# A change to a kernel

A Trainium2 kernel in raw Bass. Each change is traced through the code before it is run; then its result is given, and at the end why.

## The inputs

From the reference program:

~~~python
kernel_name = 'mk_rec_standalone_d1_rec_r8_745814'
_drawn_inputs = setup_inputs
def setup_inputs(seed: int=0):
    np.random.seed(seed)
    _w = jnp.asarray
    def _rec_inputs():
        import jax
        import jax.numpy as jnp
        _rk = jax.random.key(seed)
        r_x0 = -0.000292821 + 1.00034 * jax.random.normal(jax.random.fold_in(_rk, 1), (512, 32, 64), jnp.float32)
        return r_x0
    r_x0 = _rec_inputs()
    def _L0_rec_setup():
        import jax, jax.numpy as jnp
        import numpy as np
        B, M, D = (256, 32, 64)
        SIZES = (128, 128, 128)
        def _cin(x0, Ws, bs):
            h = x0
            outs = []
            n = len(Ws)
            for i in range(n):
                H = h.shape[1]
                Wk = Ws[i].reshape(Ws[i].shape[0], H, M)
                xk = jax.nn.relu(jnp.einsum('bhd,bmd,ohm->bod', h, x0, Wk) + bs[i][None, :, None])
                if i != n - 1:
                    half = xk.shape[1] // 2
                    outs.append(xk[:, :half])
                    h = xk[:, half:]
                else:
                    outs.append(xk)
            return jnp.concatenate([o.sum(axis=-1) for o in outs], axis=1)
        key = jax.random.key(seed)
        ks = jax.random.split(key, 7)
        x0 = jax.random.normal(ks[0], (B, M, D), dtype=jnp.float32)
        inp = {'x0': x0}
        prev = M
        for i, s in enumerate(SIZES):
            inp[f'W{i + 1}'] = jax.random.normal(ks[1 + 2 * i], (s, prev * M), dtype=jnp.float32) * 0.05
            inp[f'b{i + 1}'] = jnp.zeros((s,), dtype=jnp.float32)
            prev = s // 2 if i != len(SIZES) - 1 else s
        return inp
    _L0_rec_all = _L0_rec_setup()
    _L0_rec_in = {k: v for k, v in _L0_rec_all.items() if k in ('W1', 'b1', 'W2', 'b2', 'W3', 'b3')}
    del _L0_rec_all
    return {'r_x0': r_x0, 'L0_rec_W1': _L0_rec_in['W1'], 'L0_rec_b1': _L0_rec_in['b1'], 'L0_rec_W2': _L0_rec_in['W2'], 'L0_rec_b2': _L0_rec_in['b2'], 'L0_rec_W3': _L0_rec_in['W3'], 'L0_rec_b3': _L0_rec_in['b3']}
def setup_inputs(seed=0):
    import zlib
    import numpy as np
    out = dict(_drawn_inputs(seed))
    spreads = {'L0_rec_b1': (0.0, 0.34), 'L0_rec_b2': (0.0, 0.398), 'L0_rec_b3': (0.0, 0.358)}
    factors = {}
    for name, (base, spread) in spreads.items():
        noise = np.random.default_rng([zlib.crc32(name.encode()), seed]).standard_normal(out[name].shape)
        drawn = base * np.exp(spread * noise) if base else spread * noise
        out[name] = jnp.asarray(drawn.astype(out[name].dtype))
    for name, factor in factors.items():
        out[name] = (out[name] * factor).astype(out[name].dtype)
    return out
~~~

## The kernel

This version passes the check below. Lines that stand in the diff are not repeated here, as marked.

~~~python
import concourse.bass as bass
from concourse import mybir
from contextlib import ExitStack
import numpy as np
B, M, D = 512, 32, 64
HID, OUT = 64, 128
TOK = B * D
T = 512
BT = T // D
TILES = TOK // T
BLK = 32
# ... lines 12 to 69 stand in the diff
        WF = sb("WF", [128, 2, G, OUT])
        WH = sb("WH", [128, 2, NS, G, OUT], f32r)
        WL = sb("WL", [128, 2, NS, G, OUT], f32r)
        bias_sb = sb("bias_sb", [128, 3])
# ... lines 74 to 185 stand in the diff
            dve.wait_ge(w1t_loaded, 16)
# ... lines 187 to 428 stand in the diff
    f = {k: np.asarray(v) for k, v in inputs.items()}
    hrow, xrow = shift_rows()
    x = f["r_x0"].transpose(1, 0, 2).reshape(M, TOK)
    xpad = np.concatenate([x, x], axis=0)
    w = f["L0_rec_W1"].reshape(OUT, M, M)
    w1 = w[:, hrow, xrow[:, :C1]].transpose(1, 2, 0)
    w1t = w[:, xrow[:, :G], hrow].transpose(1, 2, 0)
    upper_first = np.r_[HID:OUT, 0:HID]
# ... lines 437 to 444 stand in the diff
        "bias": np.stack([f["L0_rec_b1"], f["L0_rec_b2"][upper_first], f["L0_rec_b3"]], axis=1),
        "ident": np.eye(128, dtype=x.dtype),
    }
    arrays = {"in_" + k: np.ascontiguousarray(v) for k, v in arrays.items()}
    nc = bacc.Bacc("TRN2", target_bir_lowering=False, num_devices=1)
    args = [nc.dram_tensor(k, v.shape, mybir.dt.from_np(v.dtype), kind="ExternalInput").ap() for k, v in arrays.items()]
    args.append(nc.dram_tensor("out", (B, 2 * OUT), mybir.dt.float32, kind="ExternalOutput").ap())
    cin_kernel(nc, *args)
    return run_bass_kernel_spmd(nc, [arrays], core_ids=[0]).results[0]["out"]
~~~

## The check

Each version is built for the chip and then run in the instruction-level simulator with its race detector on. The run must end, and the outputs must be finite and agree with the reference within bounds. A version can fail by a data race, a semaphore race, a deadlock, NaN or inf, wrong values, a read of memory that it has not written, or a refusal by the build. The simulator fills memory that was never written with NaN and refuses most reads of bytes that still belong to an earlier tile.

## Change 1, to the kernel above

~~~diff
--- before.py
+++ after.py
@@ -12,58 +12,34 @@
 NB = 128 // BLK
 XC = M // NB
 C1 = 5
-SUMMED = range(1, 13)
-C23 = 2 * XC
 G = 4
-JG = G // 2
-Q = C23 // G
+Q = 4
 PLAIN = 2
-SPLIT = [0, 1, 3]
-BY_POOL = {1: [0, 1], 2: [0, 3]}
-BY_DVE = {1: [3], 2: [1]}
+SPLIT = (0, 1, 3)
+NS = len(SPLIT)
 XSLOTS, WSLOTS, SSLOTS = 4, 2, 3
-XP_SLOT = [0, 1, 2, 0, 1, 2, 0, 1]
-FIRST, LAST = 4, TILES
-ADDS = {
-    "wide": (1, 1, 1),
-    "split": (0, len(SPLIT), len(SPLIT)),
-    "pool": (0, len(BY_POOL[1]), len(BY_POOL[2])),
-    "dve": (0, len(BY_DVE[1]), len(BY_DVE[2])),
-    "xp": (0, Q, Q),
-}
+BLOCKS = B // 128
 def shift_rows():
     p = np.arange(128)
     s = NB * np.arange(XC)[None, :] + (p // BLK)[:, None]
     return (p % BLK)[:, None], ((p % BLK)[:, None] + s) % M
-class Step:
-    def __init__(self, i, at):
-        self.i, self.at = i, at
-        self.in_loop = not isinstance(i, int)
-    def earlier(self, steps):
-        return Step(self.i - steps, self.at - steps)
-    def has(self, layer):
-        return self.in_loop or 0 <= self.at - layer < TILES
-    def tile(self, layer):
-        return self.i - layer
-    def before(self, what):
-        adds = ADDS[what]
-        if self.in_loop:
-            per, less = sum(adds), sum(n * layer for layer, n in enumerate(adds))
-            return self.i * per - less, self.at * per - less
-        n = sum(adds[layer] * (0 <= k - layer < TILES) for k in range(self.at) for layer in range(3))
-        return n, n
-    def number(self, what, layer, k):
-        k += sum(ADDS[what][below] for below in range(layer) if self.has(below))
-        n, at = self.before(what)
-        return n + k, at + k
+def live(t):
+    return 0 <= t < TILES
+def wide_before(i, layer):
+    n = sum(live(k - l) for k in range(i) for l in range(3))
+    return n + sum(live(i - l) for l in range(layer))
+def split_before(i, layer, k):
+    n = NS * sum(live(s - l) for s in range(i) for l in (1, 2))
+    return n + NS * sum(live(i - l) for l in range(1, layer)) + k
 def cin_kernel(nc, xpad, w1, w1t, w2, w3, bias, ident_in, out):
     f32, f32r = mybir.dt.float32, mybir.dt.float32r
     ALU, ACT, AX = mybir.AluOpType, mybir.ActivationFunctionType, mybir.AxisListType
-    NS = len(SPLIT)
     ctx = ExitStack()
     with ctx:
         def sb(name, shape, dt=f32):
             return ctx.enter_context(nc.sbuf_tensor(name, shape, dt))
+        def ps(name, shape):
+            return ctx.enter_context(nc.psum_tensor(name, shape, f32))
         def sem(name):
             return ctx.enter_context(nc.semaphore(name))
         W1 = sb("W1", [128, C1, OUT])
@@ -74,112 +50,89 @@
         ident = sb("ident", [128, 128])
         X = sb("X", [128, XSLOTS, XC, T])
         XD = sb("XD", [128, 2, T])
-        H = [sb("H2", [128, 1, 2, T]), sb("H3", [128, 2, 2, T])]
+        H = [sb("H2", [128, 2, T]), sb("H3", [128, 2, T])]
         ZW = sb("ZW", [128, WSLOTS, G, T])
         ZN = sb("ZN", [128, T])
         ZS = sb("ZS", [128, SSLOTS, G, T])
         ZH = sb("ZH", [128, SSLOTS, G, T], f32r)
         ZL = sb("ZL", [128, SSLOTS, G, T], f32r)
-        SUMS = sb("SUMS", [128, 3, B])
+        R12 = sb("R12", [128, T])
+        R3 = sb("R3", [128, T])
+        S12 = sb("S12", [128, B + BT])
+        S3 = sb("S3", [128, B])
         W1T = ZW[:, 0, :, 0:OUT]
         WS = ZS[:, 0:2, 0:NS, :].rearrange("p w n (g o) -> p w n g o", g=G)
         OUTS = XD[:, :, :].rearrange("p a (b c) -> p (a b) c", b=2)
-        ACC = [ctx.enter_context(nc.psum_tensor(f"ACC{n}", [128, T], f32)) for n in range(2)]
-        XP = ctx.enter_context(nc.psum_tensor("XP", [128, 3, JG, T], f32))
-        TR = [XP[:, n // JG, n % JG, :] for n in range(B // 128)]
+        ACC = [ps(f"ACC{n}", [128, T]) for n in range(3)]
+        XDP = ps("XDP", [128, T])
+        HP = [ps("HP2", [128, 2, T]), ps("HP3", [128, 2, T])]
+        TR = [HP[0][:, 0, :], HP[0][:, 1, :], ACC[0][:, :], ACC[1][:, :]]
         w1_loaded, w1t_loaded = sem("w1_loaded"), sem("w1t_loaded")
         ws_loaded = [sem("ws_loaded2"), sem("ws_loaded3")]
         wf_loaded = [sem("wf_loaded2"), sem("wf_loaded3")]
         small_loaded = sem("small_loaded")
         w1_summed, w_high, w_low = sem("w1_summed"), sem("w_high"), sem("w_low")
+        cleared = sem("cleared")
         x_loaded = [sem(f"x_loaded{n}") for n in range(XSLOTS)]
         xd_loaded = [sem(f"xd_loaded{n}") for n in range(2)]
-        xp_ready = sem("xp_ready")
+        xd_copied = sem("xd_copied")
+        h_loaded = [sem("h_loaded2"), sem("h_loaded3")]
+        h_copied = [sem("h_copied2"), sem("h_copied3")]
         wide_ready, wide_used = sem("wide_ready"), sem("wide_used")
         narrow_ready, narrow_used = sem("narrow_ready"), sem("narrow_used")
-        prod_ready, high_ready = sem("prod_ready"), sem("high_ready")
-        low_by_pool, low_by_dve = sem("low_by_pool"), sem("low_by_dve")
-        split_used = sem("split_used")
+        prod_ready = sem("prod_ready")
+        prods_done = [sem("prods_done2"), sem("prods_done3")]
+        high_ready, low_ready, split_used = sem("high_ready"), sem("low_ready"), sem("split_used")
         relu_done = [sem(f"relu_done{n}") for n in range(3)]
-        summed = sem("summed")
-        h_copied = [[sem("h_copied2")], [sem("h_copied3_0"), sem("h_copied3_1")]]
+        sums12, sums3 = sem("sums12"), sem("sums3")
         tr_done, outs_ready, stored = sem("tr_done"), sem("outs_ready"), sem("stored")
         block = ctx.enter_context(nc.Block())
-        def wait_product(engine, step, layer, q):
-            if q == PLAIN:
-                engine.wait_ge(wide_ready, step.number("wide", layer, 0)[0] + 1)
-            else:
-                engine.wait_ge(prod_ready, step.number("split", layer, SPLIT.index(q))[0] + 1)
-        def wait_low(engine, step, layer, q):
-            if q in BY_POOL[layer]:
-                engine.wait_ge(low_by_pool, step.number("pool", layer, BY_POOL[layer].index(q))[0] + 1)
-            else:
-                engine.wait_ge(low_by_dve, step.number("dve", layer, BY_DVE[layer].index(q))[0] + 1)
-        def wait_split_free(engine, step, layer, q):
-            n, at = step.number("split", layer, SPLIT.index(q))
-            if at >= SSLOTS:
-                engine.wait_ge(split_used, n - SSLOTS + 1)
-        def last_user(step, layer, key, same):
-            users = [(step.earlier(back), l, k) for back in range(4) for l in (2, 1, 0) for k in reversed(range(Q))
-                     if step.at >= back and step.earlier(back).has(l) and (back or (l, k) < (layer, key))]
-            return next((u for u in users if same(*u)), None)
-        def acc_of(step, layer):
-            return (step.at + layer) % 2
-        def steps(engine, body):
-            for i in range(FIRST):
-                body(Step(i, i))
-            with engine.Fori(FIRST, LAST - XSLOTS + 1, XSLOTS) as i:
-                for u in range(XSLOTS):
-                    body(Step(i + u, FIRST + u))
-            for i in range(LAST, TILES + 3):
-                body(Step(i, i))
         @block.sync
         def _(sp):
-            def load_x(t, at):
-                slot = at % XSLOTS
+            def load_x(t):
+                slot = t % XSLOTS
                 for k in range(NB):
                     src = bass.AP(xpad.tensor, k * TOK + t * T, [[TOK, BLK], [NB * TOK, XC], [1, T]])
                     sp.dma_start(X[BLK * k:BLK * k + BLK, slot, :, :], src).then_inc(x_loaded[slot], 16)
-            def load_xd(t, at):
+            def load_xd(t):
                 for k in range(NB):
                     src = bass.AP(xpad.tensor, t * T, [[TOK, BLK], [1, T]])
-                    sp.dma_start(XD[BLK * k:BLK * k + BLK, at % 2, :], src).then_inc(xd_loaded[at % 2], 16)
-            def copy_hidden(step, layer):
-                slots = h_copied[layer]
-                slot = (step.at - layer) % len(slots)
-                sp.wait_ge(relu_done[layer], step.tile(layer) + 1)
-                lay0, lay1 = H[layer][:, slot, 0, :], H[layer][:, slot, 1, :]
+                    sp.dma_start(XD[BLK * k:BLK * k + BLK, t % 2, :], src).then_inc(xd_loaded[t % 2], 16)
+            def spread_hidden(t, layer):
+                sp.wait_ge(relu_done[layer], t + 1)
+                lay0, lay1 = H[layer][:, 0, :], H[layer][:, 1, :]
                 src = HID if layer == 0 else 0
-                sp.dma_start(lay0[HID - src:2 * HID - src, :], lay0[src:src + HID, :]).then_inc(slots[slot], 16)
+                sp.dma_start(lay0[HID - src:2 * HID - src, :], lay0[src:src + HID, :]).then_inc(h_loaded[layer], 16)
                 for p in range(0, 128, BLK):
                     half = src + (BLK if p % HID == 0 else 0)
-                    sp.dma_start(lay1[p:p + BLK, :], lay0[half:half + BLK, :]).then_inc(slots[slot], 16)
+                    sp.dma_start(lay1[p:p + BLK, :], lay0[half:half + BLK, :]).then_inc(h_loaded[layer], 16)
             sp.dma_start(W1[:, :, :], w1).then_inc(w1_loaded, 16)
             sp.dma_start(W1T, w1t).then_inc(w1t_loaded, 16)
-            load_xd(0, 0)
-            load_x(0, 0)
+            load_xd(0)
+            load_x(0)
             sp.dma_start(bias_sb[:, :], bias).then_inc(small_loaded, 16)
             sp.dma_start(ident[:, :], ident_in).then_inc(small_loaded, 16)
             for w, wd in enumerate((w2, w3)):
                 for n, q in enumerate(SPLIT):
                     sp.dma_start(WS[:, w, n, :, :], wd[:, G * q:G * q + G, :]).then_inc(ws_loaded[w], 16)
                 sp.dma_start(WF[:, w, :, :], wd[:, G * PLAIN:G * PLAIN + G, :]).then_inc(wf_loaded[w], 16)
-            def body(step):
-                if step.in_loop or step.at + 1 < TILES:
-                    if step.at >= 1:
-                        sp.wait_ge(narrow_ready, step.i)
-                        if step.at >= 3:
-                            sp.wait_ge(xp_ready, step.before("xp")[0])
-                    load_xd(step.i + 1, step.at + 1)
-                    load_x(step.i + 1, step.at + 1)
-                for layer in (0, 1):
-                    if step.has(layer):
-                        copy_hidden(step, layer)
-            steps(sp, body)
-            for n in range(B // 128):
+            for i in range(TILES + 2):
+                t = i + 1
+                if live(t):
+                    if t >= 2:
+                        sp.wait_ge(xd_copied, t - 1)
+                    load_xd(t)
+                    if t >= XSLOTS:
+                        sp.wait_ge(prods_done[1], t - XSLOTS + 1)
+                    load_x(t)
+                if live(i):
+                    spread_hidden(i, 0)
+                if live(i - 1):
+                    spread_hidden(i - 1, 1)
+            for n in range(BLOCKS):
                 sp.wait_ge(outs_ready, n + 1)
                 sp.dma_start(out[128 * n:128 * n + 128, :], OUTS[:, n, :]).then_inc(stored, 16)
-            sp.wait_ge(stored, 16 * (B // 128))
+            sp.wait_ge(stored, 16 * BLOCKS)
         @block.vector
         def _(dve):
             dve.wait_ge(w1_loaded, 16)
@@ -187,242 +140,223 @@
             for p0, p1, j0, j1 in ((32, 64, 0, 1), (64, 128, 0, 1), (0, 128, 1, 3), (0, 32, 3, 4)):
                 w = W1[p0:p1, j0:j1, :]
                 nc.vector.tensor_tensor(w, w, W1T[p0:p1, j0:j1, :], ALU.add).then_inc(w1_summed, 1)
+            nc.vector.memset(S12[HID:2 * HID, 0:BT], 0.0).then_inc(cleared, 1)
+            nc.vector.memset(S12[0:HID, B:B + BT], 0.0).then_inc(cleared, 1)
             dve.wait_ge(w1_summed, 4)
-            def wide_slot(step, layer):
-                n, at = step.number("wide", layer, 0)
-                if at >= WSLOTS:
+            def wide_slot(i, layer):
+                n = wide_before(i, layer)
+                if n >= WSLOTS:
                     dve.wait_ge(wide_used, n - WSLOTS + 1)
-                return ZW[:, at % WSLOTS, :, :]
-            def layer1(step):
-                t, at = step.tile(0), step.at
-                dve.wait_ge(xd_loaded[at % 2], 16 * NB * (t // 2 + 1))
-                dve.wait_ge(x_loaded[at % XSLOTS], 16 * NB * (t // XSLOTS + 1))
-                x, xd = X[:, at % XSLOTS, :, :], XD[:, at % 2, :]
-                p, c = xd.ap
-                four = bass.AP(xd.tensor, xd.offset, [list(p), [0, G], list(c)])
-                nc.vector.tensor_tensor(wide_slot(step, 0), four, x[:, 0:G, :], ALU.mult).then_inc(wide_ready, 1)
-                if at >= 1:
-                    dve.wait_ge(narrow_used, t)
-                nc.vector.tensor_tensor(ZN[:, :], xd, x[:, G, :], ALU.mult).then_inc(narrow_ready, 1)
-            def product(step, layer, q):
-                t, at, slots = step.tile(layer), step.at - layer, h_copied[layer - 1]
+                return ZW[:, n % WSLOTS, :, :]
+            def over(h, chunks):
+                p, c = h.ap
+                return bass.AP(h.tensor, h.offset, [list(p), [0, chunks], list(c)])
+            def layer1(i):
+                x = X[:, i % XSLOTS, :, :]
+                to = wide_slot(i, 0)
+                dve.wait_ge(xd_copied, i + 1)
+                dve.wait_ge(x_loaded[i % XSLOTS], 16 * NB * (i // XSLOTS + 1))
+                nc.vector.tensor_tensor(to, over(XDP[:, :], G), x[:, 0:G, :], ALU.mult).then_inc(wide_ready, 1)
+                if i >= 1:
+                    dve.wait_ge(narrow_used, i)
+                nc.vector.tensor_tensor(ZN[:, :], XDP[:, :], x[:, G, :], ALU.mult).then_inc(narrow_ready, 1)
+            def product(i, layer, q):
+                t = i - layer
                 if q == 0:
-                    dve.wait_ge(slots[at % len(slots)], 16 * (1 + NB) * (t // len(slots) + 1))
-                dve.wait_ge(xp_ready, step.number("xp", layer, q)[0] + 1)
-                h, x = H[layer - 1][:, at % len(slots), :, :], XP[:, XP_SLOT[Q * (layer - 1) + q], :, :]
-                p, a, c = h.ap
-                h = bass.AP(h.tensor, h.offset, [list(p), list(a), [0, JG], list(c)])
-                p, j, c = x.ap
-                x = bass.AP(x.tensor, x.offset, [list(p), [0, 2], list(j), list(c)])
+                    dve.wait_ge(h_copied[layer - 1], t + 1)
+                h = over(HP[layer - 1][:, q // 2, :], G)
+                x = X[:, t % XSLOTS, G * (q % 2):G * (q % 2) + G, :]
                 if q == PLAIN:
-                    to, done = wide_slot(step, layer), wide_ready
-                else:
-                    at = step.number("split", layer, SPLIT.index(q))[1]
-                    if at >= SSLOTS:
-                        before = last_user(step, layer, q, lambda s, l, k: l and k in SPLIT
-                                           and (at - s.number("split", l, SPLIT.index(k))[1]) % SSLOTS == 0)
-                        wait_low(dve, *before)
-                    to, done = ZS[:, at % SSLOTS, :, :], prod_ready
-                to = to.rearrange("p (a j) t -> p a j t", a=2)
-                nc.vector.tensor_tensor(to, h, x, ALU.mult).then_inc(done, 1)
-            def low(step, layer, q):
-                n, at = step.number("split", layer, SPLIT.index(q))
-                wait_split_free(dve, step, layer, q)
-                dve.wait_ge(high_ready, n + 1)
-                nc.vector.tensor_tensor(ZL[:, at % SSLOTS, :, :], ZS[:, at % SSLOTS, :, :], ZH[:, at % SSLOTS, :, :],
-                                        ALU.subtract).then_inc(low_by_dve, 1)
-            def sums(step):
-                dve.wait_ge(relu_done[2], step.tile(3) + 1)
-                acc = ACC[acc_of(step.earlier(1), 2)][:, :]
-                nc.vector.reduce_sum(SUMS[:, 2, bass.ds(BT * step.tile(3), BT)], acc.rearrange("p (b d) -> p b d", d=D),
-                                     AX.X).then_inc(summed, 1)
+                    nc.vector.tensor_tensor(wide_slot(i, layer), h, x, ALU.mult).then_inc(wide_ready, 1)
+                    return
+                n = split_before(i, layer, SPLIT.index(q))
+                if n >= SSLOTS:
+                    dve.wait_ge(low_ready, n - SSLOTS + 1)
+                nc.vector.tensor_tensor(ZS[:, n % SSLOTS, :, :], h, x, ALU.mult).then_inc(prod_ready, 1)
+            def sum12(i):
+                lo, hi = (0 if live(i) else HID), (2 * HID if live(i - 1) else HID)
+                if live(i):
+                    dve.wait_ge(relu_done[0], i + 1)
+                if live(i - 1):
+                    dve.wait_ge(relu_done[1], i)
+                nc.vector.reduce_sum(S12[lo:hi, BT * i:BT * i + BT],
+                                     R12[lo:hi, :].rearrange("p (b d) -> p b d", d=D), AX.X).then_inc(sums12, 1)
+            def sum3(t):
+                dve.wait_ge(relu_done[2], t + 1)
+                nc.vector.reduce_sum(S3[:, BT * t:BT * t + BT],
+                                     R3[:, :].rearrange("p (b d) -> p b d", d=D), AX.X).then_inc(sums3, 1)
             def gather(n):
                 dve.wait_ge(tr_done, n + 1)
                 tr, o = TR[n], OUTS[:, n, :]
                 nc.vector.tensor_copy(o[:, 0:HID], tr[:, 0:HID])
                 nc.vector.tensor_copy(o[:, HID:2 * HID], tr[:, OUT + HID:2 * OUT])
                 nc.vector.tensor_copy(o[:, OUT:2 * OUT], tr[:, 2 * OUT:3 * OUT]).then_inc(outs_ready, 1)
-            def body(step):
-                if not step.in_loop and step.at == 1:
+            for i in range(TILES + 3):
+                if i == 1:
                     for w in range(2):
                         dve.wait_ge(w_high, w + 1)
                         nc.vector.tensor_tensor(WL[:, w, :, :, :], WS[:, w, :, :, :], WH[:, w, :, :, :],
                                                 ALU.subtract).then_inc(w_low, 1)
                     dve.wait_ge(w_low, 2)
-                if step.has(0):
-                    layer1(step)
-                for q in (0, 1, 2) if step.has(1) else ():
-                    product(step, 1, q)
-                if step.has(3) and step.has(1):
-                    sums(step)
-                if step.has(1):
-                    product(step, 1, 3)
-                if step.has(2):
-                    product(step, 2, 0)
-                if step.has(1):
-                    low(step, 1, 3)
-                if step.has(2):
-                    for q in (1, 2, 3):
-                        product(step, 2, q)
-                    low(step, 2, 1)
-                if step.has(3) and not step.has(1):
-                    if not step.has(2):
-                        for n in range(B // 128 - 1):
-                            gather(n)
-                    sums(step)
-            steps(dve, body)
-            gather(B // 128 - 1)
+                if live(i):
+                    layer1(i)
+                if live(i - 1):
+                    for q in range(Q):
+                        product(i, 1, q)
+                if 0 <= i - 1 <= TILES:
+                    sum12(i - 1)
+                if live(i - 2):
+                    for q in range(Q):
+                        product(i, 2, q)
+                if live(i - 2) and live(i - 3):
+                    sum3(i - 3)
+            for n in range(BLOCKS - 1):
+                gather(n)
+            sum3(TILES - 1)
+            gather(BLOCKS - 1)
         @block.gpsimd
         def _(pool):
-            def body(step):
+            for i in range(TILES + 2):
                 for layer in (1, 2):
-                    for q in BY_POOL[layer] if step.has(layer) else ():
-                        n, at = step.number("split", layer, SPLIT.index(q))
-                        wait_split_free(pool, step, layer, q)
+                    for k in range(NS) if live(i - layer) else ():
+                        n = split_before(i, layer, k)
+                        if n >= SSLOTS:
+                            pool.wait_ge(split_used, n - SSLOTS + 1)
                         pool.wait_ge(high_ready, n + 1)
-                        nc.gpsimd.tensor_tensor(ZL[:, at % SSLOTS, :, :], ZS[:, at % SSLOTS, :, :],
-                                                ZH[:, at % SSLOTS, :, :], ALU.subtract).then_inc(low_by_pool, 1)
-            steps(pool, body)
+                        nc.gpsimd.tensor_tensor(ZL[:, n % SSLOTS, :, :], ZS[:, n % SSLOTS, :, :],
+                                                ZH[:, n % SSLOTS, :, :], ALU.subtract).then_inc(low_ready, 1)
         @block.scalar
         def _(act):
+            def copy_xd(t):
+                act.wait_ge(xd_loaded[t % 2], 16 * NB * (t // 2 + 1))
+                if t >= 1:
+                    act.wait_ge(narrow_ready, t)
+                nc.scalar.activation(XDP[:, :], XD[:, t % 2, :], ACT.Copy).then_inc(xd_copied, 1)
+            def copy_hidden(t, layer):
+                act.wait_ge(h_loaded[layer], 16 * (1 + NB) * (t + 1))
+                if t >= 1:
+                    act.wait_ge(prods_done[layer], t)
+                nc.scalar.activation(HP[layer][:, :, :], H[layer][:, :, :], ACT.Copy).then_inc(h_copied[layer], 1)
+            def high(i, layer, q):
+                n = split_before(i, layer, SPLIT.index(q))
+                if n >= SSLOTS:
+                    act.wait_ge(split_used, n - SSLOTS + 1)
+                act.wait_ge(prod_ready, n + 1)
+                nc.scalar.activation(ZH[:, n % SSLOTS, :, :], ZS[:, n % SSLOTS, :, :], ACT.Copy).then_inc(high_ready, 1)
+            def relu(t, layer):
+                if layer == 0:
+                    act.wait_ge(narrow_used, t + 1)
+                else:
+                    act.wait_ge(split_used, split_before(t + layer, layer, NS - 1) + 1)
+                b = bias_sb[:, layer:layer + 1]
+                if layer == 2:
+                    if t >= 1:
+                        act.wait_ge(sums3, t)
+                    nc.scalar.activation(R3[:, :], ACC[2][:, :], ACT.Relu, bias=b).then_inc(relu_done[2], 1)
+                    return
+                hid, rest = (slice(HID, 2 * HID), slice(0, HID))[::1 if layer == 0 else -1]
+                if t >= 1:
+                    act.wait_ge(h_copied[layer], t)
+                nc.scalar.activation(H[layer][hid, 0, :], ACC[layer][hid, :], ACT.Relu, bias=b[hid, :])
+                if t + layer >= 1:
+                    act.wait_ge(sums12, t + layer)
+                nc.scalar.activation(R12[rest, :], ACC[layer][rest, :], ACT.Relu,
+                                     bias=b[rest, :]).then_inc(relu_done[layer], 1)
             for w in range(2):
                 act.wait_ge(ws_loaded[w], 16 * NS)
                 nc.scalar.activation(WH[:, w, :, :, :], WS[:, w, :, :, :], ACT.Copy).then_inc(w_high, 1)
             act.wait_ge(small_loaded, 32)
-            def copy_x(step, layer, q):
-                slot, t = XP_SLOT[Q * (layer - 1) + q], step.tile(layer)
-                before = last_user(step, layer, q, lambda s, l, k: l and XP_SLOT[Q * (l - 1) + k] == slot)
-                if before:
-                    wait_product(act, *before)
-                if q == 0:
-                    act.wait_ge(x_loaded[(step.at - layer) % XSLOTS], 16 * NB * (t // XSLOTS + 1))
-                nc.scalar.activation(XP[:, slot, :, :], X[:, (step.at - layer) % XSLOTS, JG * q:JG * q + JG, :],
-                                     ACT.Copy).then_inc(xp_ready, 1)
-            def high(step, layer, q):
-                n, at = step.number("split", layer, SPLIT.index(q))
-                wait_split_free(act, step, layer, q)
-                act.wait_ge(prod_ready, n + 1)
-                nc.scalar.activation(ZH[:, at % SSLOTS, :, :], ZS[:, at % SSLOTS, :, :], ACT.Copy).then_inc(high_ready, 1)
-            def relu_hidden(step, layer):
-                slot = (step.at - layer) % len(h_copied[layer])
-                acc, to = ACC[acc_of(step, layer)], H[layer][:, slot, 0, :]
-                for b in range(BT):
-                    last = nc.scalar.activation(to[:, D * b:D * b + D], acc[:, D * b:D * b + D], ACT.Relu,
-                                                bias=bias_sb[:, layer:layer + 1],
-                                                accum_out=SUMS[:, layer, bass.ds(BT * step.tile(layer) + b, 1)])
-                last.then_inc(relu_done[layer], 1)
-            def relu_last(step):
-                act.wait_ge(split_used, step.before("split")[0])
-                acc = ACC[acc_of(step.earlier(1), 2)][:, :]
-                nc.scalar.activation(acc, acc, ACT.Relu, bias=bias_sb[:, 2:3]).then_inc(relu_done[2], 1)
-            def relu_second(step):
-                act.wait_ge(split_used, step.number("split", 1, NS - 1)[0] + 1)
-                if step.at >= 3:
-                    wait_product(act, step.earlier(1), 2, Q - 1)
-                relu_hidden(step, 1)
-            def body(step):
-                if step.has(1):
-                    for q in (0, 1, 2):
-                        copy_x(step, 1, q)
-                if not step.in_loop and step.at == 2:
-                    relu_second(step.earlier(1))
-                if step.has(1):
-                    high(step, 1, 0)
-                    copy_x(step, 1, 3)
-                if step.has(3) and step.has(1):
-                    relu_last(step)
-                if step.has(1):
-                    high(step, 1, 1)
-                for q in (0, 1) if step.has(2) else ():
-                    copy_x(step, 2, q)
-                if step.has(1):
-                    high(step, 1, 3)
-                if step.has(0):
-                    act.wait_ge(narrow_used, step.tile(0) + 1)
-                    if step.has(1):
-                        wait_product(act, step, 1, Q - 1)
-                    relu_hidden(step, 0)
-                if step.has(2):
-                    copy_x(step, 2, 2)
-                    high(step, 2, 0)
-                    copy_x(step, 2, 3)
-                    high(step, 2, 1)
-                if step.has(1) and step.at >= 2:
-                    relu_second(step)
-                if step.has(2):
-                    high(step, 2, 3)
-                if step.has(3) and not step.has(1):
-                    relu_last(step)
-            steps(act, body)
+            copy_xd(0)
+            for i in range(TILES + 2):
+                if live(i - 1):
+                    high(i, 1, 0)
+                    high(i, 1, 1)
+                if live(i - 3):
+                    relu(i - 3, 2)
+                if live(i - 2):
+                    copy_hidden(i - 2, 1)
+                if live(i - 1):
+                    high(i, 1, 3)
+                if live(i + 1):
+                    copy_xd(i + 1)
+                if live(i - 2):
+                    high(i, 2, 0)
+                if live(i):
+                    relu(i, 0)
+                if live(i - 2):
+                    high(i, 2, 1)
+                    high(i, 2, 3)
+                if live(i):
+                    copy_hidden(i, 0)
+                if live(i - 1):
+                    relu(i - 1, 1)
+            relu(TILES - 1, 2)
         @block.tensor
         def _(pe):
-            def free_acc(step, layer):
-                before = last_user(step, layer, 0, lambda s, l, k: acc_of(s, l) == acc_of(step, layer))
-                if before:
-                    s, l, _ = before
-                    pe.wait_ge(summed if l == 2 else relu_done[l], s.tile(l) + 1)
-                return ACC[acc_of(step, layer)]
-            def layer1(step):
-                acc = free_acc(step, 0)
-                if not step.in_loop and step.at == 0:
+            def layer1(i):
+                if i == 0:
                     pe.wait_ge(w1_summed, 4)
-                n, at = step.number("wide", 0, 0)
+                else:
+                    pe.wait_ge(relu_done[0], i)
+                n = wide_before(i, 0)
                 pe.wait_ge(wide_ready, n + 1)
                 for g in range(G):
-                    last = nc.tensor.matmul(acc[:, :], W1[:, g, :], ZW[:, at % WSLOTS, g, :], start=(g == 0), stop=False)
+                    last = nc.tensor.matmul(ACC[0][:, :], W1[:, g, :], ZW[:, n % WSLOTS, g, :], start=(g == 0), stop=False)
                 last.then_inc(wide_used, 1)
-                pe.wait_ge(narrow_ready, step.tile(0) + 1)
-                nc.tensor.matmul(acc[:, :], W1[:, G, :], ZN[:, :], start=False, stop=True).then_inc(narrow_used, 1)
-            def plain(step, layer, acc):
-                n, at = step.number("wide", layer, 0)
+                pe.wait_ge(narrow_ready, i + 1)
+                nc.tensor.matmul(ACC[0][:, :], W1[:, G, :], ZN[:, :], start=False, stop=True).then_inc(narrow_used, 1)
+            def plain(i, layer):
+                n = wide_before(i, layer)
                 pe.wait_ge(wide_ready, n + 1)
                 for g in range(G):
-                    last = nc.tensor.matmul(acc[:, :], WF[:, layer - 1, g, :], ZW[:, at % WSLOTS, g, :],
-                                            start=(g == 0), stop=False)
+                    last = nc.tensor.matmul(ACC[layer][:, :], WF[:, layer - 1, g, :], ZW[:, n % WSLOTS, g, :],
+                                            start=False, stop=False)
                 last.then_inc(wide_used, 1)
-            def split(step, layer, acc, q):
+            def split(i, layer, q):
                 k = SPLIT.index(q)
-                n, at = step.number("split", layer, k)
+                n = split_before(i, layer, k)
                 wh, wl = WH[:, layer - 1, k, :, :], WL[:, layer - 1, k, :, :]
                 pe.wait_ge(high_ready, n + 1)
-                for part in (wl, wh):
-                    for g in range(G):
-                        nc.tensor.matmul(acc[:, :], part[:, g, :], ZH[:, at % SSLOTS, g, :], start=False, stop=False)
-                wait_low(pe, step, layer, q)
-                for g in range(G):
-                    last = nc.tensor.matmul(acc[:, :], wh[:, g, :], ZL[:, at % SSLOTS, g, :],
-                                            start=False, stop=(q == SPLIT[-1] and g == G - 1))
+                for g in range(G):
+                    nc.tensor.matmul(ACC[layer][:, :], wl[:, g, :], ZH[:, n % SSLOTS, g, :],
+                                     start=(k == 0 and g == 0), stop=False)
+                for g in range(G):
+                    nc.tensor.matmul(ACC[layer][:, :], wh[:, g, :], ZH[:, n % SSLOTS, g, :], start=False, stop=False)
+                pe.wait_ge(low_ready, n + 1)
+                for g in range(G):
+                    last = nc.tensor.matmul(ACC[layer][:, :], wh[:, g, :], ZL[:, n % SSLOTS, g, :],
+                                            start=False, stop=(k == NS - 1 and g == G - 1))
                 last.then_inc(split_used, 1)
             def turn(n):
-                if n == 0:
-                    pe.wait_ge(small_loaded, 32)
-                    for layer in (0, 1):
-                        pe.wait_ge(relu_done[layer], TILES)
-                    pe.wait_ge(summed, 128 * (B // 128 - 1) // BT)
-                for layer in range(3):
-                    last = nc.tensor.transpose(TR[n][:, OUT * layer:OUT * layer + OUT],
-                                               SUMS[:, layer, 128 * n:128 * n + 128], ident[:, :])
-                last.then_inc(tr_done, 1)
-            def body(step):
-                if step.has(0):
-                    layer1(step)
+                a = 128 * n
+                nc.tensor.transpose(TR[n][:, 0:OUT], S12[:, a:a + 128], ident[:, :])
+                nc.tensor.transpose(TR[n][:, OUT:2 * OUT], S12[:, a + BT:a + BT + 128], ident[:, :])
+                nc.tensor.transpose(TR[n][:, 2 * OUT:3 * OUT], S3[:, a:a + 128], ident[:, :]).then_inc(tr_done, 1)
+            for i in range(TILES + 2):
+                if live(i):
+                    layer1(i)
                 for layer in (1, 2):
-                    if not step.has(layer):
+                    if not live(i - layer):
                         continue
-                    acc = free_acc(step, layer)
-                    if not step.in_loop and step.at == layer:
+                    if i == layer:
                         pe.wait_ge(wf_loaded[layer - 1], 16)
                         pe.wait_ge(w_low, layer)
-                    plain(step, layer, acc)
-                    for q in SPLIT:
-                        if not step.in_loop and step.at == TILES + 1 and q == SPLIT[-1]:
-                            pe.wait_ge(prod_ready, step.number("split", 2, NS - 1)[0] + 1)
-                            for n in range(B // 128 - 1):
+                    if i > layer:
+                        pe.wait_ge(relu_done[layer], i - layer)
+                    for q in range(Q):
+                        if i == TILES + 1 and q == Q - 1:
+                            pe.wait_ge(cleared, 2)
+                            pe.wait_ge(small_loaded, 32)
+                            pe.wait_ge(sums12, TILES + 1)
+                            pe.wait_ge(sums3, 128 * (BLOCKS - 1) // BT)
+                            for n in range(BLOCKS - 1):
                                 turn(n)
-                        split(step, layer, acc, q)
-            steps(pe, body)
-            pe.wait_ge(summed, TILES)
-            turn(B // 128 - 1)
+                        if q == PLAIN:
+                            plain(i, layer)
+                        else:
+                            split(i, layer, q)
+            pe.wait_ge(sums3, TILES)
+            turn(BLOCKS - 1)
 def kernel(**inputs):
     import concourse.bacc as bacc
     from concourse.bass_utils import run_bass_kernel_spmd
@@ -437,8 +371,8 @@
     def arranged(w, order):
         w = w.reshape(OUT, HID, M)[order]
         half = (np.arange(128) // BLK)[:, None] % 2
-        chunks = [w[:, BLK * ((half + lay) % 2) + hrow, xrow[:, j:j + JG]] for j in range(0, XC, JG) for lay in (0, 1)]
-        return np.concatenate(chunks, axis=2).transpose(1, 2, 0)
+        lays = [w[:, BLK * ((half + lay) % 2) + hrow, xrow] for lay in (0, 1)]
+        return np.concatenate(lays, axis=2).transpose(1, 2, 0)
     arrays = {
         "xpad": xpad, "w1": w1, "w1t": w1t,
         "w2": arranged(f["L0_rec_W2"], upper_first), "w3": arranged(f["L0_rec_W3"], np.arange(OUT)),
~~~

### Trace

1. The diff, hunk by hunk.
 - Constants: `Q = 4`, module-level `NS`, `BLOCKS`. `Step`, `ADDS`, `BY_POOL`, `XP_SLOT` and the runtime loop go; `live`, `wide_before` and `split_before` come.
 - Buffers: one-slot `H`; new `R12`, `R3`, `S12`, `S3` for `SUMS`; three `ACC`, `XDP`, `HP` for `XP`.
 - Semaphores: new `cleared`, `xd_copied`, `h_loaded`, `prods_done`, `low_ready`, `sums12`, `sums3`; `h_copied` changes meaning.
 - SP: unrolled loads and `spread_hidden`.
 - DVE: memsets, products with the hidden operand in PSUM, `sum12`, `sum3`.
 - Pool: all low parts. ACT: copies into PSUM, `high`, `relu`. PE: one bank per layer.
 - Host: `arranged` concatenates the two layouts.

2. PSUM space. `T = 512`, so a row of T fp32 is 2 KiB, one bank. `ACC` takes 3, `XDP` 1, `HP` 2 + 2. That is 8 of 8 banks, which fits.

3. SBUF bytes per partition: X 65536, XD 4096, H 8192, ZW 16384, ZN 2048, ZS/ZH/ZL 73728, R12+R3 4096, S12 2080, S3 2048, W1 2560, WF 4096, WH+WL 24576, bias 12, ident 512. The sum is 209964. The Trainium skill's SBUF page gives about 208 KiB usable, 212992. The old version held SUMS 6144 and H 12288 where this one holds 16416 for H, R and S, so it needed 211980. The new total is smaller and fits.

4. Weight order. `lays` has 8 columns for each of lay 0 and lay 1, 16 in all. `product` uses `HP[..][:, q // 2, :]` with X chunks `G * (q % 2)`; q = 2 means lay 1, chunks 0 to 3, columns 8 to 11, which is `G * PLAIN`. Lay 1 at p = 0 takes hidden 32..63 from `half = src + BLK`, and the host uses `(half + 1) % 2`. They agree.

5. Startup, i = 0. SP loads XD and X. ACT runs `copy_xd(0)` after `xd_loaded[0]` reaches 64 and raises `xd_copied` to 1. DVE waits `xd_copied >= 1`, fills ZW slot 0 and ZN, and raises `narrow_ready` to 1. W1T lies in ZW slot 0, but DVE has waited `w1_summed` 4 before that. PE runs layer 1 into ACC0 and raises `narrow_used` to 1.
 ACT at i = 0 runs `copy_xd(1)` (waits `narrow_ready >= 1`), `relu(0, 0)` (waits `narrow_used >= 1`) and `copy_hidden(0, 0)`.

6. Can `copy_hidden(0, 0)` proceed? It waits `h_loaded[0] >= 16 * 5`. SP at i = 0 first issues loads for tile 1, which need no wait, then `spread_hidden(0, 0)` after `relu_done[0] >= 1`, five DMAs of 16 each. The value 80 is reached. With t = 0 the `prods_done` wait is skipped. `h_copied[0]` becomes 1.

7. DVE at i = 1 waits `w_high` and makes `WL`, then runs `layer1(1)` and `product(1, 1, q)`. For q = 0 it waits `h_copied[0] >= 1`, which is met. Split numbers are 0, 1, 2 and go to ZS slots 0, 1, 2 with no `low_ready` wait. WS overlays ZS, but `w_high` 2 and `w_low` 2 order those reads first. The increments are `prod_ready` 1, 2, 3 and `wide_ready`. Then `sum12(0)` needs `relu_done[0] >= 1` and reads partitions 0..63 only, since `live(-1)` is false.

8. ACT at i = 1 runs `high(1,1,0)`, `high(1,1,1)`, `high(1,1,3)` (n = 0, 1, 2; `prod_ready` up to 3), `copy_xd(2)` (`narrow_ready >= 2`), and `relu(1, 0)`. That relu needs `narrow_used >= 2`, `h_copied[0] >= 1` and `sums12 >= 1`, all reached by the preceding steps. Next comes `copy_hidden(1, 0)`:
 `act.wait_ge(h_loaded[layer], 16 * (1 + NB) * (t + 1))` reaches 160 once SP spreads tile 1. Then `if t >= 1: act.wait_ge(prods_done[layer], t)` wants `prods_done[0] >= 1`. Which instruction raises it?

9. Every `then_inc` on DVE: `w1_summed`, `cleared`, `wide_ready`, `narrow_ready`, `prod_ready`, `sums12`, `sums3`, `outs_ready`, `w_low`. `product` ends in `.then_inc(wide_ready, 1)` for q = 2 and `.then_inc(prod_ready, 1)` for the others. Neither mentions `prods_done`, and q = 3 has no special branch.
 Pool raises `low_ready`. ACT raises `w_high`, `xd_copied`, `h_copied`, `high_ready`, `relu_done`. PE raises `wide_used`, `narrow_used`, `split_used`, `tr_done`. SP raises the load semaphores, `h_loaded` and `stored`. `prods_done` appears only at its creation and in two waits: this one and SP's `sp.wait_ge(prods_done[1], t - XSLOTS + 1)`.

10. Could an unprinted line raise it? The hunks meet the printed lines: old line 186 is `dve.wait_ge(w1t_loaded, 16)`, the diff resumes at 187 and runs to 428, and the remaining gap 437 to 444 is host code. So no line raises it, and the value stays 0.

11. What the blocked wait holds. ACT stops in i = 1 before `relu(0, 1)`. DVE at i = 2 runs `layer1(2)`, whose `xd_copied >= 3` was met by `copy_xd(2)`, then `product(2, 1, 0)` waits `h_copied[0] >= 2`, which is never raised. SP passes i = 1's `spread_hidden(1, 0)` and stops at `spread_hidden(0, 1)` on `relu_done[1] >= 1`. PE waits `relu_done[0] >= 2`, met, then runs `layer1(2)` and stops at `high_ready >= 4`. Pool stops on `high_ready` too. SP's own wait for tile 4 would never be satisfied either.

12. Does a race come earlier? XDP is rewritten for tile t after `narrow_ready >= t`; ZN's product is the later of DVE's two reads, and DVE is strict FIFO by the Trainium skill's PSUM page. XD's slot is reloaded after `xd_copied >= t - 1`, which is tile t − 2's copy. H's readers of tile 0 are covered by `h_copied[0] >= 1`, which itself followed all five DMAs. ACC0 is rewritten by PE for tile 1 after `relu_done[0] >= 1`, carried by the second of ACT's two FIFO reads of that bank. R12 is rewritten for tile 1 after `sums12 >= 1`. None of these is open before the stall.

13. Accumulation start: layers 1 and 2 open with `start=(k == 0 and g == 0)` at q = 0, and `plain` at q = 2 has `start=False`. Each layer has its own bank, so groups do not clear one another. DVE takes one PSUM operand and one SBUF operand per product, which is legal.

14. Weighing: space, layout and the first tile's ordering close. The missing increment of `prods_done` is met on every schedule, first at `copy_hidden(1, 0)` on ACT, and every engine then waits on it. The forecast is a hang.

Verdict before the run: it deadlocks (chance of passing: 3 in 100).

### Result

The version deadlocked.

~~~text
DeadlockException: Deadlock detected!
simulate(): machine quiescent with 9 timeline(s) still parked — deadlock:
  Core 0: ACT is stuck at I-4542 (Activation, kernel.py:239): prods_done2 (Sem127) is 0 and must be >= 1. Nothing found on this core adds to it.
  Core 0: PL is stuck at I-3368 (TensorTensor, kernel.py:226): high_ready (Sem129) is 3 and must be >= 4. ACT I-4549 (Activation, kernel.py:245) would add 1, but comes 4 instructions after I-4542, where ACT is stuck; 380 more instructions would add to it.
  Core 0: DVE is stuck at I-1515 (EventSemaphore, just before kernel.py:175): h_copied2 (Sem120) is 1 and must be >= 2. ACT I-4542 (Activation, kernel.py:239) would add 1, but ACT is stuck at it; 62 more instructions would add to it.
  Core 0: SP is stuck at I-102 (DMACopy, kernel.py:105): relu_done1 (Sem133) is 0 and must be >= 1. ACT I-4546 (Activation, kernel.py:263) would add 1, but comes 2 instructions after I-4542, where ACT is stuck; 63 more instructions would add to it.
  Core 0: PE is stuck at I-7142 (EventSemaphore, just before kernel.py:321): relu_done1 (Sem133) is 0 and must be >= 1. ACT I-4546 (Activation, kernel.py:263) would add 1, but comes 2 instructions after I-4542, where ACT is stuck; 63 more instructions would add to it.
~~~

## Trying a fix

Steps 8 and 9 found it: ACT is stuck at I-4542 because `prods_done2` stays 0 and must be >= 1. The waits on both `prods_done` semaphores need a signal of the last product. `prod_ready` already gives it, since q = 3 comes last on DVE, so both waits can count it.

~~~diff
--- before.py
+++ after.py
@@ -82,5 +82,4 @@
         narrow_ready, narrow_used = sem("narrow_ready"), sem("narrow_used")
         prod_ready = sem("prod_ready")
-        prods_done = [sem("prods_done2"), sem("prods_done3")]
         high_ready, low_ready, split_used = sem("high_ready"), sem("low_ready"), sem("split_used")
         relu_done = [sem(f"relu_done{n}") for n in range(3)]
@@ -124,5 +123,5 @@
                     load_xd(t)
                     if t >= XSLOTS:
-                        sp.wait_ge(prods_done[1], t - XSLOTS + 1)
+                        sp.wait_ge(prod_ready, split_before(t - XSLOTS + 2, 2, NS - 1) + 1)
                     load_x(t)
                 if live(i):
@@ -236,5 +235,5 @@
                 act.wait_ge(h_loaded[layer], 16 * (1 + NB) * (t + 1))
                 if t >= 1:
-                    act.wait_ge(prods_done[layer], t)
+                    act.wait_ge(prod_ready, split_before(t + layer, layer + 1, NS - 1) + 1)
                 nc.scalar.activation(HP[layer][:, :, :], H[layer][:, :, :], ACT.Copy).then_inc(h_copied[layer], 1)
             def high(i, layer, q):
~~~

For t = 1 the ACT counts are 3 and 9, and SP waits for 9 at t = 4: exactly the last products of tile 0. The q = 2 read precedes q = 3 in DVE's order. Each wait names a product that does not need the waiting instruction, so no cycle forms. The risk is a wrong count or a later fault that the stall hid; the remaining waits, followed through one steady step and the tail, close. Chance of passing: 88 in 100.

The patched version passed the check.

The run confirms that waits on `prod_ready` end the stall and that the rest of the pipeline and its tail pass; the patched version was not run on a chip. The patch cures the fault: it gives up no overlap, because q = 3 is DVE's last product of each tile and layer anyway, and it keeps the whole design of the change. The SP hunk and the ACT hunk were tested only together. No other printed wait lacks its increment.

## Why change 1 failed

A `wait_ge` for 1 or more is satisfiable only if some instruction raises its semaphore. The Trainium skill's page on debugging hangs lists unsatisfiable semaphore waits as a cause, so a chip would hang too (not run). Before the change, ACT guarded its rewrites of `H` with `wait_product`, called with `Q - 1` and so on `prod_ready`, and SP guarded the reload of `X` with `xp_ready`. Both were raised.

The trace in hindsight. Steps 8 to 10 decided it: the wait in `copy_hidden(1, 0)`, the list of every increment, and the check that no unprinted engine code could raise `prods_done`. The byte total of step 3, 209964, and the count of 80 in step 6 hold.

Step 11 is false on one engine: PE "stops at `high_ready >= 4`". At i = 2, layer 1, `pe.wait_ge(relu_done[layer], i - layer)` comes before any `split`, so PE waits for `relu_done1` at 1, as the message prints. The `high_ready` wait for 4 is the one where Pool stands.

The second wait without an increment that the trace named, SP's on `prods_done[1]`, was real and is replaced in the patched version; the failing run never reached it.

To carry over. When a change renames or adds semaphores, list for each `wait_ge` the `then_inc` that raises it. A first trip that skips the wait, as t = 0 does here, hides a missing one until the second.
